# Rework of the update stage: bias and self term moved onto TensorE ahead of the aggregate, Gelu read straight from PSUM, packed gather buffer, reordered preparation

A Trainium2 kernel in raw Bass, reviewed for correctness before it was run.

## The reference

~~~python
import numpy as np
import jax
import jax.numpy as jnp
def _softmax(x, axis=-1):
    return jax.nn.softmax(x, axis=axis)
def _gelu(x):
    return jax.nn.gelu(x, approximate=True)
def _silu(x):
    return jax.nn.silu(x)
def _sigmoid(x):
    return jax.nn.sigmoid(x)
def _layernorm(x, axis=-1, eps=1e-05):
    m = jnp.mean(x, axis=axis, keepdims=True)
    v = jnp.var(x, axis=axis, keepdims=True)
    return (x - m) / jnp.sqrt(v + eps)
def _scatter_add(tgt, idx, src, axis=0):
    return tgt.at[idx].add(src)
def _segment_sum(src, seg, n):
    return jax.ops.segment_sum(src, seg, n)
kernel_name = 'mk_adj_resnorm_d1_adj_r2_6d6bda'
def setup_inputs(seed: int=0):
    np.random.seed(seed)
    _w = jnp.asarray
    def _rec_inputs():
        import jax
        import jax.numpy as jnp
        _gk = jax.random.key(seed)
        x = -0.003407 + 1.001 * jax.random.normal(jax.random.fold_in(_gk, 1), (1354, 128), jnp.float32)
        _w = (1.0 + jnp.arange(1354, dtype=jnp.float32)) ** (-0.5)
        _w = _w / _w.mean()
        _pij = jnp.clip(0.0014771 * _w[:, None] * _w[None, :], 0.0, 1.0)
        _a = jax.random.uniform(jax.random.fold_in(_gk, 2), (1354, 1354)) < _pij
        _a = jnp.logical_or(_a, jnp.swapaxes(_a, -1, -2))
        _a = jnp.logical_or(_a, jnp.eye(1354, dtype=bool))
        _af = _a.astype(jnp.float32)
        _af = _af * jax.random.uniform(jax.random.fold_in(_gk, 3), (1354, 1354), jnp.float32, 0.05, 1)
        adj = _af
        return (x, adj)
    x, adj = _rec_inputs()
    def _L0_gnn_setup():
        import jax, jax.numpy as jnp
        import numpy as np
        LN_EPS = 1e-05
        key = jax.random.key(seed)
        ks = jax.random.split(key, 6)
        N, D = (512, 128)
        return {'node_feats': jax.random.normal(ks[0], (N, D), dtype=jnp.float32), 'adj': jax.random.uniform(ks[1], (N, N), dtype=jnp.float32), 'msg_w': jax.random.normal(ks[2], (D, 2 * D), dtype=jnp.float32) * 0.05, 'msg_b': jax.random.normal(ks[3], (D,), dtype=jnp.float32) * 0.05, 'upd_w': jax.random.normal(ks[4], (D, 2 * D), dtype=jnp.float32) * 0.05, 'upd_b': jax.random.normal(ks[5], (D,), dtype=jnp.float32) * 0.05, 'ln_w': jnp.ones((D,), dtype=jnp.float32), 'ln_b': jnp.zeros((D,), dtype=jnp.float32)}
    _L0_gnn_all = _L0_gnn_setup()
    _L0_gnn_in = {k: v for k, v in _L0_gnn_all.items() if k in ('msg_w', 'msg_b', 'upd_w', 'upd_b', 'ln_w', 'ln_b')}
    del _L0_gnn_all
    return {'x': x, 'adj': adj, 'L0_gnn_msg_w': _L0_gnn_in['msg_w'], 'L0_gnn_msg_b': _L0_gnn_in['msg_b'], 'L0_gnn_upd_w': _L0_gnn_in['upd_w'], 'L0_gnn_upd_b': _L0_gnn_in['upd_b'], 'L0_gnn_ln_w': _L0_gnn_in['ln_w'], 'L0_gnn_ln_b': _L0_gnn_in['ln_b']}
def reference(x, adj, L0_gnn_msg_w, L0_gnn_msg_b, L0_gnn_upd_w, L0_gnn_upd_b, L0_gnn_ln_w, L0_gnn_ln_b):
    import jax
    import jax.numpy as jnp
    def _L0_gnn_ref(node_feats, adj, msg_w, msg_b, upd_w, upd_b, ln_w, ln_b):
        import jax, jax.numpy as jnp
        import numpy as np
        LN_EPS = 1e-05
        D = node_feats.shape[-1]
        s = node_feats @ msg_w[:, :D].T
        d = node_feats @ msg_w[:, D:].T
        messages = jax.nn.gelu(s[:, None, :] + d[None, :, :] + msg_b, approximate=False)
        aggregated = jnp.einsum('ijd,ij->id', messages, adj)
        combined = jnp.concatenate([node_feats, aggregated], axis=-1)
        new_feats = combined @ upd_w.T + upd_b
        h = jax.nn.gelu(new_feats, approximate=False) + node_feats
        mu = jnp.mean(h, axis=-1, keepdims=True)
        var = jnp.var(h, axis=-1, keepdims=True)
        return (h - mu) / jnp.sqrt(var + LN_EPS) * ln_w + ln_b
    x = _layernorm(x + _L0_gnn_ref(x, adj, L0_gnn_msg_w, L0_gnn_msg_b, L0_gnn_upd_w, L0_gnn_upd_b, L0_gnn_ln_w, L0_gnn_ln_b), axis=-1)
    return x
_drawn_inputs = setup_inputs
def setup_inputs(seed=0):
    import zlib
    import numpy as np
    out = dict(_drawn_inputs(seed))
    spreads = {'L0_gnn_ln_w': (1.0, 0.2), 'L0_gnn_ln_b': (0.0, 0.1)}
    factors = {'L0_gnn_msg_b': 3.884, 'L0_gnn_upd_b': 2.909}
    for name, (base, spread) in spreads.items():
        noise = np.random.default_rng([zlib.crc32(name.encode()), seed]).standard_normal(out[name].shape)
        drawn = base * np.exp(spread * noise) if base else spread * noise
        out[name] = jnp.asarray(drawn.astype(out[name].dtype))
    for name, factor in factors.items():
        out[name] = (out[name] * factor).astype(out[name].dtype)
    return out
~~~

## The kernel before

This version passed the check below.

Parts that the change does not touch are left out, as marked.

~~~python
from contextlib import ExitStack
import numpy as np
import concourse.bass as bass
from concourse import mybir
F32 = mybir.dt.float32
BF16 = mybir.dt.bfloat16
F16 = mybir.dt.float16
I32 = mybir.dt.int32
U32 = mybir.dt.uint32
ALU = mybir.AluOpType
ACT = mybir.ActivationFunctionType
AX = mybir.AxisListType
P = 128
BANK = 512
SLOTS = 8
LN_EPS = 1e-5
def layer(nc, x, adj, msg_w, msg_b, upd_w, upd_b, ln_w, ln_b, out):
    N, D = x.shape
    TILES = -(-N // P)
    FULL = N // P
    TAIL = N - FULL * P
    NP = TILES * P
    SEGS_OF_TILE = [4, 2] + [1] * (TILES - 2)
    TILE_OF_SEG = [t for t in range(TILES) for _ in range(SEGS_OF_TILE[t])]
    SEGS = len(TILE_OF_SEG)
    FIRST_SEG = [TILE_OF_SEG.index(t) for t in range(TILES)]
    SPLIT_TILES = 2
    NC = -(-N // 4) * 4
    BANKS = -(-NP // BANK)
    TPB = BANK // P
    THIRDS = [(0, -(-N // 3)), (-(-N // 3), 2 * -(-N // 3)), (2 * -(-N // 3), N)]
    STREAMS = 3
    CHUNK = 32
    MAX_CHUNKS = -(-N // CHUNK)
    SLOTS_OF_SEG = [7 if t == 1 or t == TILES - 3 or t == TILES - 1 else SLOTS for t in TILE_OF_SEG]
    FIRST_SLOT = [sum(SLOTS_OF_SEG[:seg]) for seg in range(SEGS + 1)]
    CUT = (SEGS_OF_TILE[0], SEGS - 1)
    PIECES = [(seg, lo, hi) for seg in range(SEGS)
              for lo, hi in (((0, 4), (4, SLOTS_OF_SEG[seg])) if seg in CUT else ((0, SLOTS_OF_SEG[seg]),))]
    SEG_END = [max(p for p in range(len(PIECES)) if PIECES[p][0] == seg) + 1 for seg in range(SEGS)]
    LANDED = [16 * sum(b - a for _, a, b in PIECES[p % STREAMS:p + 1:STREAMS]) for p in range(len(PIECES))]
    assert FIRST_SLOT[SEGS] * P <= TILES * NC
    HEAVY_AT = SEG_END[CUT[0]] - 1
    FILLED_BY_V = (2, 3)
    EARLY = 3
    UPDATES = [(0, 5), (5, 8), (8, 10), (10, 11)]
    NORMS = [(0, 5), (5, 8), (8, 10), (10, 11)]
    GROUP_END = [SEG_END[FIRST_SEG[b - 1] + SEGS_OF_TILE[b - 1] - 1] for _, b in UPDATES]
    NEW_BANK, _n = [], 0
    for a, b in UPDATES:
        NEW_BANK.append(_n)
        _n += -(-(b - a) // TPB)
    with ExitStack() as ctx:
        def sb(name, shape, dt):
            return ctx.enter_context(nc.sbuf_tensor(name, shape, dt))
        def pb(name, shape):
            return ctx.enter_context(nc.psum_tensor(name, shape, F32))
        def sem(name):
            return ctx.enter_context(nc.semaphore(name))
        xt = sb("xt", [P, TILES, D], F32)
        xT = sb("xT", [P, NP], F32)
        wm = sb("wm", [P, 2 * D], F32)
        wu = sb("wu", [P, 2 * D], F32)
        wT = sb("wT", [P, 4, D], F32)
        msgb_bc = sb("msgb_bc", [P, D], F32)
        updb_bc = sb("updb_bc", [P, D], F32)
        lnw_bc = sb("lnw_bc", [P, D], F32)
        lnb_bc = sb("lnb_bc", [P, D], F32)
        s_rows = sb("s_rows", [P, TILES, D], F32)
        d_rows = sb("d_rows", [P, TILES, D], F32)
        dT = sb("dT", [P, NP], F32)
        adj_sb = sb("adj_sb", [P, TILES, NC], F32)
        iota1 = sb("iota1", [P, NP], F32)
        ids = sb("ids", [P, TILES], F32)
        ident = sb("ident", [P, P], F32)
        identb = sb("identb", [P, P], BF16)
        below = sb("below", [P, P], F16)
        ones16 = sb("ones16", [P, P], F16)
        ones32 = sb("ones32", [P, TILES], F32)
        sel = sb("sel", [P, CHUNK], BF16)
        zerob = sb("zerob", [1, BANK], BF16)
        top_w = sb("top_w", [P, SEGS, SLOTS], F32)
        w_flat = top_w[:, :, :].rearrange("p s k -> p (s k)")
        top_j = sb("top_j", [P, SEGS * SLOTS], U32)
        g = sb("g", [P, SEGS, SLOTS, D], F32)
        diag = adj_sb[:, :, :].rearrange("p t n -> p (t n)")[:, 0:FIRST_SLOT[SEGS] * P].rearrange(
            "p (k q) -> p k q", q=P)
        nnz = sb("nnz", [P, TILES], F32)
        held = sb("held", [P, SEGS, SLOTS], F32)
        n_held = sb("n_held", [P, TILES], F32)
        heavy = sb("heavy", [P, TILES], F16)
# ... lines 92 to 127 left out
        small = pb("small", [P, BANK])
        def work(k):
            return work_ps[:, k * BANK:(k + 1) * BANK]
        table = nc.dram_tensor("d_table", (NP, D), F32, kind="Internal").ap()
# ... lines 132 to 183 left out
        prefilled_v = sem("prefilled_v")
        gelu_done = sem("gelu_done")
        diag_ready = sem("diag_ready")
        summed = sem("summed")
        aggS_ready = sem("aggS_ready")
        new_ps = sem("new_ps")
        new_part = sem("new_part")
        new_ready = sem("new_ready")
        act_done = sem("act_done")
        fin_step = sem("fin_step")
        var_ready = sem("var_ready")
        sd_ready = sem("sd_ready")
        out_ready = sem("out_ready")
        stored = sem("stored")
        block = ctx.enter_context(nc.Block())
        PREP_STEPS, SPLIT_STEPS = 5, 5
        @block.sync
        def _(sp):
            for k in range(BANKS):
                a, b = k * TPB, min((k + 1) * TPB, FULL)
                sp.dma_start(xt[:, a:b, :], x[a * P:b * P, :].rearrange("(t p) d -> p t d", p=P)).then_inc(x_in[k], 16)
            sp.wait_ge(x_pad, 1)
            sp.dma_start(xt[0:TAIL, FULL, :], x[FULL * P:N, :]).then_inc(xtail_in, 16)
            for t in range(SPLIT_TILES):
                sp.dma_start(adj_sb[:, t, 0:N], adj[t * P:(t + 1) * P, :]).then_inc(adj_head[t], 16)
            for k in range(BANKS):
                sp.wait_ge(d_ready, k + 1)
                a, b = k * TPB, min((k + 1) * TPB, TILES)
                sp.dma_start(table[a * P:b * P, :].rearrange("(t p) d -> p t d", p=P),
                             d_rows[:, a:b, :]).then_inc(table_out, 16)
            for u in range(STREAMS):
                t = SPLIT_TILES + u
                sp.dma_start(adj_sb[:, t, 0:N], adj[t * P:(t + 1) * P, :]).then_inc(adj_in[u], 16)
            with sp.Fori(1, 2) as i:
                for u in range(STREAMS):
                    t = i * STREAMS + SPLIT_TILES + u
                    sp.wait_ge(adj_in[u], i * 16)
                    sp.dma_start(adj_sb[:, bass.ds(t, 1), 0:N].rearrange("p o n -> p (o n)"),
                                 adj[bass.ds(t * P, P), :]).then_inc(adj_in[u], 16)
            for u in range(STREAMS):
                t = SPLIT_TILES + 2 * STREAMS + u
                rows = min(P, N - t * P)
                sp.wait_ge(adj_in[u], 32)
                if rows < P:
                    sp.wait_ge(adj_pad, 2)
                sp.dma_start(adj_sb[0:rows, t, 0:N], adj[t * P:t * P + rows, :]).then_inc(adj_in[u], 16)
            n_out = 0
            for k, (a, b) in enumerate(NORMS):
                sp.wait_ge(out_ready, k + 1)
                f = min(b, FULL)
                if a < f:
# ... lines 235 to 237 left out
                if b > FULL:
                    sp.dma_start(out[FULL * P:N, :], y[0:TAIL, FULL, :]).then_inc(stored, 16)
                    n_out += 1
            sp.wait_ge(stored, 16 * n_out)
        @block.gpsimd
        def _(pool):
            pool.iota(ids[:, :], [[P, TILES]], base=1, channel_multiplier=1,
                      allow_small_or_imprecise_dtypes=True).then_inc(consts, 1)
            for a, b in ((0, P), (P, NP)):
                pool.iota(iota1[:, a:b], [[1, b - a]], base=a + 1, channel_multiplier=0,
                          allow_small_or_imprecise_dtypes=True).then_inc(consts, 1)
            pool.wait_ge(table_out, 16 * BANKS)
            def gather(first, last):
                for p in range(first, last):
                    seg, lo, hi = PIECES[p]
                    u = p % STREAMS
                    pool.wait_ge(idx_ready, seg + 1)
                    if seg in FILLED_BY_V:
                        pool.wait_ge(prefilled_v, FILLED_BY_V.index(seg) + 1)
                    else:
                        pool.wait_ge(prefilled, seg + 1 - sum(n < seg for n in FILLED_BY_V))
                    if p >= STREAMS:
                        pool.wait_ge(g_in[u], LANDED[p - STREAMS])
                    for k in range(lo, hi):
                        n = seg * SLOTS + k
                        pool.indirect_dma_start(g[:, seg, k, :], None, table,
                                                bass.IndirectOffsetOnAxis(top_j[:, n:n + 1], 0),
                                                compute_op=ALU.add).then_inc(g_in[u], 16)
            gather(0, HEAVY_AT)
            pool.wait_ge(chunks_ready, 1)
            chunks = pool.value_load(counts[0:1, 0:1], min_val=1, max_val=MAX_CHUNKS)
            with pool.Fori(0, chunks) as c:
                pool.wait_ge(row_ix_ready, c + 1)
                pool.sem_inc(passed, 1)
                pool.indirect_dma_start(arow[:, :], None, adj,
                                        bass.IndirectOffsetOnAxis(row_ix[:, 0:1], 0)).then_inc(arow_in, 16)
            gather(HEAVY_AT, len(PIECES))
        @block.scalar
        def _(act):
            act.dma_start(wm[:, :], msg_w).then_inc(wm_in, 16)
            act.dma_start(wu[:, :], upd_w).then_inc(wu_in, 16)
            for row, vec in ((msgb_bc, msg_b), (updb_bc, upd_b), (lnw_bc, ln_w), (lnb_bc, ln_b)):
                act.dma_start(row[:, :], vec.partition_broadcast(P)).then_inc(vec_in, 16)
            for k in range(0, BANKS, 2):
                w = min(BANK, NP - k * BANK)
                act.wait_ge(xT_ps, k + 1)
                nc.scalar.copy(xT[:, k * BANK:k * BANK + w], work(k)[:, 0:w]).then_inc(xT_ready[k], 1)
            for k in range(BANKS):
                a, b = k * TPB, min((k + 1) * TPB, TILES)
                act.wait_ge(d_ps, k + 1)
                nc.scalar.copy(d_rows[:, a:b, :].rearrange("p t d -> p (t d)"),
                               aggp[:, a * P:b * P]).then_inc(d_ready, 1)
            act.preload_act_table(ACT.Gelu)
            def prefill(first, last):
                for seg in range(first, last):
                    t = TILE_OF_SEG[seg]
                    act.wait_ge(s_ready, t // TPB + 1)
                    nc.scalar.copy(g[:, seg, 0:SLOTS_OF_SEG[seg], :], s_rows[:, t, :].unsqueeze(1).broadcast_to(
                        [P, SLOTS_OF_SEG[seg], D])).then_inc(prefilled, 1)
            scratch = [msg[:, 0, :], msg[:, 1, :], y[:, :, :].rearrange("p t d -> p (t d)")[:, 0:N]]
            def count(u, n, col):
                act.wait_ge(abs_done, n + 1)
                nc.scalar.activation(scratch[u], scratch[u], ACT.Sign, accum_out=col).then_inc(nnz_ready, 1)
            prefill(0, 2)
# ... lines 302 to 306 left out
            for k in range(BANKS):
                w = min(BANK, NP - k * BANK)
                act.wait_ge(dT_ps, k + 1)
                nc.scalar.copy(dT[:, k * BANK:k * BANK + w],
                               aggp[:, k * BANK:k * BANK + w]).then_inc(dT_ready, 1)
            act.wait_ge(nnz_ready, SPLIT_TILES)
            with act.Fori(0, (TILES - SPLIT_TILES) // STREAMS) as i:
                for u in range(STREAMS + 1):
# ... lines 315 to 324 left out
                    if u > 0:
                        act.wait_ge(abs_done, t)
                        act.sem_inc(passed, 1)
                        nc.scalar.activation(scratch[u - 1], scratch[u - 1], ACT.Sign,
                                             accum_out=nnz[:, bass.ds(t - 1, 1)]).then_inc(nnz_ready, 1)
            def slots(first, last):
                for p in range(first, last):
                    seg, lo, hi = PIECES[p]
                    act.wait_ge(g_in[p % STREAMS], LANDED[p])
                    gs = g[:, seg, lo:hi, :].rearrange("p k d -> p (k d)")
                    nc.scalar.activation(gs, gs, ACT.Gelu).then_inc(gelu_done, 1)
            def prepare(c):
                act.wait_ge(sTh_ps, c + 1)
                nc.scalar.copy(sTh[:, :], small[:, P:P + CHUNK]).then_inc(sTh_ready, 1)
            def heavy_rows():
                chunks = act.value_load(counts[0:1, 0:1], min_val=1, max_val=MAX_CHUNKS)
                with act.Fori(0, chunks) as c:
                    second = slice(CHUNK, 2 * CHUNK)
                    act.wait_ge(parts_ready, c * SPLIT_STEPS + 2)
                    nc.scalar.copy(part[second, :], arow[second, :]).then_inc(part1_ready, 1)
                    act.wait_ge(sTh_ready, c + 1)
                    act.sem_inc(passed, 1)
# ... lines 347 to 357 left out
            def sums(k):
                a, b = UPDATES[k]
                act.wait_ge(summed, GROUP_END[k])
                nc.scalar.copy(aggS[:, a * P:b * P], aggp[:, a * P:b * P]).then_inc(aggS_ready, 1)
            def update(k):
                a, b = UPDATES[k]
                act.wait_ge(new_ready, k + 1)
                nc.scalar.activation(h[:, a:b, :], h[:, a:b, :], ACT.Gelu).then_inc(act_done, 1)
            def root(n):
                a, b = NORMS[n // 2]
                act.wait_ge(var_ready, n + 1)
                nc.scalar.activation(sd[:, a:b], var[:, a:b], ACT.Sqrt).then_inc(sd_ready, 1)
            prefill(FIRST_SEG[1], FIRST_SEG[1] + 3)
            slots(0, EARLY)
            prefill(FIRST_SEG[1] + 3, SEGS)
            prepare(0)
            act.wait_ge(nnz_ready, TILES)
            act.wait_ge(dT_ready, BANKS)
            act.wait_ge(chunks_ready, 1)
            slots(EARLY, HEAVY_AT)
# ... lines 378 to 414 left out
        def _(v):
            v.memset(xt[TAIL // 32 * 32:P, FULL, :], 0.0).then_inc(x_pad, 1)
            v.memset(adj_sb[:, :, N:NC], 0.0).then_inc(adj_pad, 1)
            v.memset(adj_sb[TAIL // 32 * 32:P, FULL, 0:N], 0.0).then_inc(adj_pad, 1)
            v.wait_ge(consts, 2)
            q1 = iota1[:, 0:P]
            v.tensor_scalar(ident[:, :], q1, ids[:, 0:1], None, ALU.is_equal).then_inc(masks, 1)
            v.tensor_scalar(identb[:, :], q1, ids[:, 0:1], None, ALU.is_equal).then_inc(masks, 1)
            v.tensor_scalar(below[:, :], q1, ids[:, 0:1], None, ALU.is_gt).then_inc(masks, 1)
            v.memset(ones16[:, :], 1.0).then_inc(masks, 1)
            v.memset(ones32[:, :], 1.0).then_inc(masks, 1)
            v.memset(zerob[:, :], 0.0).then_inc(masks, 1)
            v.tensor_scalar(chunk_start[:, :], iota1[0:1, 0:MAX_CHUNKS], -1.0, float(CHUNK), ALU.add, ALU.mult)\
             .then_inc(starts_ready, 1)
            v.tensor_scalar(pair_start[:, :], iota1[0:1, 0:CHUNK // 2], -1.0, 2.0, ALU.add, ALU.mult)\
             .then_inc(starts_ready, 1)
            v.wait_ge(masks, 2)
            v.tensor_tensor(sel[:, :], identb[:, 0:CHUNK], identb[:, CHUNK:2 * CHUNK], ALU.add).then_inc(sel_half, 1)
            v.wait_ge(sel_half, 1)
            v.tensor_tensor(sel[:, :], sel[:, :], identb[:, 2 * CHUNK:3 * CHUNK], ALU.add).then_inc(masks, 1)
            v.wait_ge(wT_ps, 1)
            v.tensor_copy(wT[:, 0:2, :].rearrange("p a d -> p (a d)"), work(3)[:, 0:2 * P]).then_inc(wT_ready, 1)
            v.wait_ge(xT_ps, 2)
            v.tensor_copy(xT[:, BANK:2 * BANK], work(1)).then_inc(xT_ready[1], 1)
            v.wait_ge(wT_ps, 2)
            v.tensor_copy(wT[:, 2:4, :].rearrange("p a d -> p (a d)"), work(3)[:, 2 * P:4 * P]).then_inc(wT_ready, 1)
            n_found = 0
            def segment(seg):
                t = TILE_OF_SEG[seg]
                parts, q = SEGS_OF_TILE[t], seg - FIRST_SEG[t]
                if parts == 1:
                    return adj_sb[:, t, :], 1, 0
                return adj_sb[:, t, :].rearrange("p (n q) -> p q n", q=parts)[:, q, :], parts, q
            def largest(seg):
                t = TILE_OF_SEG[seg]
# ... lines 450 to 457 left out
            def columns(seg):
# ... lines 459 to 463 left out
                if step == 1:
                    ins.then_inc(idx_ready, 1)
                else:
                    n_found += 1
                    ins.then_inc(found, 1)
                    v.wait_ge(found, n_found)
                    v.tensor_scalar(tj, tj, float(step), float(first), ALU.mult, ALU.add).then_inc(idx_ready, 1)
            v.wait_ge(adj_pad, 1)
            largest(0)
            for seg in range(SEGS):
# ... lines 474 to 477 left out
                if 0 <= k < BANKS:
                    a, b = k * TPB, min((k + 1) * TPB, TILES)
                    if k == 0:
                        v.wait_ge(vec_in, 64)
                    v.wait_ge(s_ps, k + 1)
                    v.tensor_tensor(s_rows[:, a:b, :],
                                    work(k)[:, 0:(b - a) * P].rearrange("p (t d) -> p t d", d=D),
                                    msgb_bc[:, :].unsqueeze(1).broadcast_to([P, b - a, D]),
                                    ALU.add).then_inc(s_ready, 1)
                if k == BANKS:
                    v.wait_ge(s_ready, 1)
                    for n in FILLED_BY_V:
                        v.tensor_copy(g[:, n, 0:SLOTS_OF_SEG[n], :], s_rows[:, TILE_OF_SEG[n], :].unsqueeze(1).broadcast_to(
                            [P, SLOTS_OF_SEG[n], D])).then_inc(prefilled_v, 1)
            v.wait_ge(idx_ready, SEGS)
            for seg in range(SEGS):
                if SLOTS_OF_SEG[seg] < SLOTS:
                    v.memset(top_w[:, seg, SLOTS_OF_SEG[seg]:SLOTS], 0.0).then_inc(cleared, 1)
            n_list = 0
            def link(ins):
                nonlocal n_list
                n_list += 1
                ins.then_inc(list_step, 1)
                v.wait_ge(list_step, n_list)
            v.wait_ge(cleared, sum(k < SLOTS for k in SLOTS_OF_SEG))
            link(v.tensor_scalar(held[:, :, :], top_w[:, :, :], 0.0, None, ALU.is_gt))
            for t in range(SPLIT_TILES):
                a, b = FIRST_SEG[t], FIRST_SEG[t] + SEGS_OF_TILE[t]
                v.tensor_reduce(n_held[:, t:t + 1], held[:, a:b, :].rearrange("p s k -> p (s k)"),
                                AX.X, ALU.add).then_inc(list_step, 1)
                n_list += 1
            link(v.tensor_reduce(n_held[:, SPLIT_TILES:TILES], held[:, FIRST_SEG[SPLIT_TILES]:SEGS, :],
# ... lines 510 to 513 left out
            for t in range(SPLIT_TILES):
                tw = top_w[:, FIRST_SEG[t]:FIRST_SEG[t] + SEGS_OF_TILE[t], :]
                v.tensor_scalar(tw, tw, light[:, t:t + 1], None, ALU.mult).then_inc(list_step, 1)
                n_list += 1
            v.wait_ge(heavy_ready, 1)
# ... lines 519 to 521 left out
            link(v.tensor_tensor_scan(upto[:, :], ones32[:, :], total, 0.0, ALU.mult, ALU.add))
            v.tensor_scalar(over[:, :], chunk_start[:, :], upto[0:1, TILES - 1:TILES], None, ALU.is_lt).then_inc(list_step, 1)
            n_list += 1
            v.tensor_copy(left[:, :], upto[0:1, TILES - 1:TILES]).then_inc(list_step, 1)
            n_list += 1
            link(v.tensor_tensor(place[:, :], upto[:, :], total, ALU.subtract))
            v.tensor_reduce(n_chunks[:, :], over[:, :], AX.X, ALU.add).then_inc(list_step, 1)
            n_list += 1
            link(v.scalar_tensor_tensor(place[:, :], place[:, :], 1.0, within, ALU.add, ALU.add))
            v.tensor_scalar(counts[0:1, 0:1], n_chunks[:, :], 1.0, None, ALU.max).then_inc(chunks_ready, 1)
            link(v.tensor_tensor(place[:, :], place[:, :], heavy[:, :], ALU.mult))
            v.wait_ge(s_ready, BANKS)
            v.wait_ge(consts, 3)
            for k in range(3):
                v.sem_inc(third_used[k], 2)
            def prepare(c):
# ... lines 538 to 544 left out
                v.tensor_tensor(picked[:, :, :], pick[:, :, :],
                                ids[:, :].unsqueeze(2).broadcast_to([P, TILES, CHUNK]), ALU.mult).then_inc(chunk_step, 1)
                v.wait_ge(chunk_step, base + 2)
                v.tensor_reduce(id_sum[:, :], picked[:, :, :].rearrange("p t q -> p q t"),
                                AX.X, ALU.add).then_inc(id_summed, 1)
                v.wait_ge(id_summed, c + 1)
                v.tensor_copy(id_rep[:, :, :], id_sum[:, :].unsqueeze(1).broadcast_to(
                    [P, P // CHUNK, CHUNK])).then_inc(id_rep_ready, 1)
                v.tensor_scalar(place[:, :], place[:, :], -float(CHUNK), None, ALU.add).then_inc(chunk_step, 1)
                v.tensor_scalar(pair_in[:, :], pair_start[:, :], left[0:1, 0:1], None, ALU.is_lt).then_inc(pair_step, 1)
                v.wait_ge(pair_step, c * 3 + 1)
                v.tensor_scalar(left[:, :], left[:, :], -float(CHUNK), None, ALU.add).then_inc(pair_step, 1)
                v.tensor_reduce(pairs_f[:, :], pair_in[:, :], AX.X, ALU.add).then_inc(pair_step, 1)
                v.wait_ge(pair_step, c * 3 + 3)
                v.tensor_scalar(counts[0:1, 1:2], pairs_f[:, :], 1.0, None, ALU.max).then_inc(chunk_step, 1)
                v.wait_ge(ids_ps, c + 1)
                v.tensor_copy(row_id[:, :], small[:, 40:41]).then_inc(chunk_step, 1)
                v.tensor_scalar(row_ix[:, :], small[:, 40:41], -1.0, 0.0, ALU.add, ALU.max).then_inc(row_ix_ready, 1)
            def heavy_rows():
                chunks = v.value_load(counts[0:1, 0:1], min_val=1, max_val=MAX_CHUNKS)
                with v.Fori(0, chunks) as c:
# ... lines 566 to 592 left out
                    for k in range(3):
                        v.wait_ge(third_used[k], c * CHUNK + pairs * 2 + 2)
                    v.tensor_tensor(aggh[:, :], sum3[:, 0, :], sum3[:, 1, :], ALU.add).then_inc(two_summed, 1)
                    v.wait_ge(two_summed, c + 1)
                    v.tensor_tensor(aggh[:, :], aggh[:, :], sum3[:, 2, :], ALU.add).then_inc(aggh_ready, 1)
                    v.wait_ge(agghT_ps, c + 1)
                    v.tensor_copy(agghT[:, :], small[0:CHUNK, 2 * P:3 * P]).then_inc(agghT_ready, 1)
# ... lines 600 to 609 left out
            n_fin = 0
            def flink(ins, wait=True):
                nonlocal n_fin
                n_fin += 1
                ins.then_inc(fin_step, 1)
                if wait:
                    v.wait_ge(fin_step, n_fin)
            def norm_stats(src, a, b, n):
                for t in range(a, b):
                    flink(v.bn_stats(stats[:, t, :], src[:, t, :]), wait=t == b - 1)
                for t in range(a, b):
                    flink(v.bn_aggr(mv[:, t, :], stats[:, t, :]), wait=t == b - 1)
                v.tensor_scalar(var[:, a:b], mv[:, a:b, 1], LN_EPS, None, ALU.add).then_inc(var_ready, 1)
                v.wait_ge(sd_ready, n + 1)
                flink(v.reciprocal(rstd[:, a:b], sd[:, a:b]))
            def update(k):
                a, b = UPDATES[k]
                v.wait_ge(new_ps, k + 1)
                for lo in range(0, b - a, TPB):
                    m = min(TPB, b - a - lo)
                    bank = work((NEW_BANK[k] + lo // TPB) % 4)
                    v.tensor_tensor(h[:, a + lo:a + lo + m, :],
                                    bank[:, 0:m * P].rearrange("p (t d) -> p t d", d=D),
                                    updb_bc[:, :].unsqueeze(1).broadcast_to([P, m, D]),
                                    ALU.add).then_inc(new_part, 1)
                v.wait_ge(new_part, NEW_BANK[k] + -(-(b - a) // TPB))
                v.sem_inc(new_ready, 1)
            def norms(k):
                a, b = NORMS[k]
                n = b - a
                for m, (lo, hi) in enumerate(UPDATES):
                    if a <= lo < b:
                        v.wait_ge(act_done, m + 1)
                        flink(v.tensor_tensor(h[:, lo:hi, :], h[:, lo:hi, :], xt[:, lo:hi, :], ALU.add))
                norm_stats(h, a, b, 2 * k)
                for t in range(a, b):
                    flink(v.tensor_scalar(y[:, t, :], h[:, t, :], mv[:, t, 0:1], rstd[:, t:t + 1],
                                          ALU.subtract, ALU.mult), wait=t == b - 1)
                flink(v.tensor_tensor(y[:, a:b, :], y[:, a:b, :],
# ... lines 649 to 655 left out
            prepare(0)
            tw = top_w[:, FIRST_SEG[SPLIT_TILES]:SEGS, :]
            link(v.tensor_tensor(tw, tw, light[:, SPLIT_TILES:TILES].unsqueeze(2).broadcast_to(
                [P, TILES - SPLIT_TILES, SLOTS]), ALU.mult))
            v.wait_ge(chunks_ready, 1)
            diags(0, EARLY)
            heavy_rows()
            diags(EARLY, SEGS)
            v.tensor_tensor(xb[:, :, :], xt[:, :, :], lnb_bc[:, :].unsqueeze(1).broadcast_to([P, TILES, D]),
                            ALU.add).then_inc(xb_done, 1)
            v.wait_ge(xb_done, 1)
            update(0)
            norms(0)
            update(1)
            norms(1)
            update(2)
            norms(2)
            update(3)
            norms(3)
        @block.tensor
        def _(pe):
            pe.wait_ge(masks, 1)
            def transpose_w(n):
                src = (wm, wu)[n]
                pe.wait_ge((wm_in, wu_in)[n], 16)
                for m in range(2):
                    ins = pe.transpose(work(3)[:, (2 * n + m) * P:(2 * n + m + 1) * P], src[:, m * D:(m + 1) * D],
                                       ident[:, :])
                ins.then_inc(wT_ps, 1)
            def transpose_x(k):
                a, b = k * TPB, min((k + 1) * TPB, TILES)
# ... lines 687 to 689 left out
                for t in range(a, b):
                    ins = pe.transpose(work(k)[:, (t - a) * P:(t - a + 1) * P], xt[:, t, :], ident[:, :])
                ins.then_inc(xT_ps, 1)
            def features(n, k, dst, done):
                pe.wait_ge(wT_ready, 1)
                pe.wait_ge(xT_ready[k], 1)
                a, b = k * TPB, min((k + 1) * TPB, TILES)
                for t in range(a, b):
                    ins = pe.matmul(dst[:, (t - a) * P:(t - a + 1) * P], xT[:, t * P:(t + 1) * P], wT[:, n, :],
                                    start=True, stop=True)
                ins.then_inc(done, 1)
            transpose_x(0)
            transpose_w(0)
            transpose_x(1)
            features(1, 0, aggp[:, 0:BANK], d_ps)
            transpose_x(2)
            transpose_w(1)
            for k in range(1, BANKS):
                features(1, k, aggp[:, k * BANK:(k + 1) * BANK], d_ps)
            for k in range(BANKS):
                features(0, k, work(k), s_ps)
            for k in range(BANKS):
                w = min(BANK, NP - k * BANK)
                pe.wait_ge(d_ready, k + 1)
                pe.matmul(aggp[:, k * BANK:k * BANK + w], wT[:, 1, :], xT[:, k * BANK:k * BANK + w],
                          start=True, stop=True).then_inc(dT_ps, 1)
            pe.wait_ge(masks, 7)
            for k in range(BANKS):
                pe.wait_ge(dT_ready, k + 1)
                ins = pe.matmul(aggp[:, k * BANK:(k + 1) * BANK], zerob[0:1, 0:P], zerob[0:1, :],
                                start=True, stop=False, skip_group_check=True)
            ins.then_inc(agg_ready, 1)
            pe.wait_ge(heavy_ready, 1)
            pe.matmul(small[:, 0:TILES], below[:, :], heavy[:, :], start=True, stop=True)
            pe.matmul(small[:, 16:16 + TILES], ones16[:, :], heavy[:, :], start=True, stop=True)\
              .then_inc(places_ps, 1)
            pe.wait_ge(s_ready, BANKS)
            def prepare(c):
                pe.wait_ge(id_rep_ready, c + 1)
                pe.matmul(small[:, 40:41], id_rep[:, :, :].rearrange("p a q -> p (a q)"),
                          ones32[:, 0:1], start=True, stop=True).then_inc(ids_ps, 1)
                pe.wait_ge(row_ix_ready, c + 1)
                for t in range(TILES):
                    ins = pe.matmul(small[:, P:P + CHUNK], s_rows[:, t, :], pick[:, t, :],
                                    start=(t == 0), stop=(t == TILES - 1))
                ins.then_inc(sTh_ps, 1)
            def heavy_rows():
                pe.wait_ge(chunks_ready, 1)
                chunks = pe.value_load(counts[0:1, 0:1], min_val=1, max_val=MAX_CHUNKS)
                with pe.Fori(0, chunks) as c:
# ... lines 740 to 742 left out
                    with pe.Fori(0, pairs) as q:
                        for e in range(2):
                            r = q * 2 + e
                            for k, (lo, hi) in enumerate(THIRDS):
                                pe.wait_ge(third_used[k], c * CHUNK + r + 2)
                                pe.matmul(work(k)[:, 0:hi - lo], sel[:, bass.ds(r, 1)].broadcast_to([P, P]),
                                          part[:, lo:hi], start=True, stop=True).then_inc(row_ps[k], 1)
                    pe.wait_ge(aggh_ready, c + 1)
                    pe.transpose(small[0:CHUNK, 2 * P:3 * P], aggh[:, :], ident[:, :]).then_inc(agghT_ps, 1)
                    pe.wait_ge(agghT_ready, c + 1)
                    pe.wait_ge(spread_ready, c + 1)
                    for k in range(BANKS):
                        w = min(BANK, NP - k * BANK)
                        ins = pe.matmul(aggp[:, k * BANK:k * BANK + w], agghT[:, :], spread[:, k * BANK:k * BANK + w],
                                        start=False, stop=False, skip_group_check=True)
                    ins.then_inc(agg_ready, 1)
                    with pe.If(c + 1 < chunks):
                        prepare(c + 1)
                    pe.end_ifs()
            def slots(first, last):
                for p in range(first, last):
                    seg, lo, hi = PIECES[p]
                    t = TILE_OF_SEG[seg]
                    pe.wait_ge(gelu_done, p + 1)
                    pe.wait_ge(diag_ready, seg + 1)
                    for k in range(lo, hi):
                        ins = pe.matmul(aggp[:, t * P:(t + 1) * P], g[:, seg, k, :], diag[:, FIRST_SLOT[seg] + k, :],
                                        start=False, stop=(k == hi - 1), skip_group_check=True)
                    ins.then_inc(summed, 1)
            def new_features(k):
                a, b = UPDATES[k]
                pe.wait_ge(aggS_ready, k + 1)
                for n in range(b - a):
                    t = a + n
                    bank = NEW_BANK[k] + n // TPB
                    if n % TPB == 0 and bank >= 4:
                        users = [m for m in range(k) if NEW_BANK[m] <= bank - 4]
                        pe.wait_ge(new_ready, users[-1] + 1)
                    o = work(bank % 4)[:, (n % TPB) * P:(n % TPB + 1) * P]
                    pe.matmul(o, aggS[:, t * P:(t + 1) * P], wT[:, 3, :], start=True, stop=False)
                    ins = pe.matmul(o, xT[:, t * P:(t + 1) * P], wT[:, 2, :], start=False, stop=True)
                ins.then_inc(new_ps, 1)
            prepare(0)
            slots(0, EARLY)
            heavy_rows()
            slots(EARLY, GROUP_END[0])
            new_features(0)
            slots(GROUP_END[0], GROUP_END[1])
            new_features(1)
            slots(GROUP_END[1], GROUP_END[2])
            new_features(2)
            slots(GROUP_END[2], GROUP_END[3])
            new_features(3)
_INS = ['x', 'adj', 'L0_gnn_msg_w', 'L0_gnn_msg_b', 'L0_gnn_upd_w', 'L0_gnn_upd_b', 'L0_gnn_ln_w', 'L0_gnn_ln_b']
def kernel(**inputs):
    import concourse.bacc as _bacc
    from concourse.bass_utils import run_bass_kernel_spmd as _run
    nc = _bacc.Bacc("TRN2", target_bir_lowering=False, num_devices=1)
    arrays, args = {}, []
    for name in _INS:
        a = np.ascontiguousarray(inputs[name])
        arrays[f"in_{name}_dram"] = a
        args.append(nc.dram_tensor(f"in_{name}_dram", a.shape, mybir.dt.from_np(a.dtype), kind="ExternalInput").ap())
    shape = inputs["x"].shape
    out = nc.dram_tensor("out_0_dram", shape, F32, kind="ExternalOutput").ap()
# ... lines 808 to 811 left out
~~~

## The change

The change shortens the tail of the kernel. TensorE adds `upd_b` with a one-row matmul and computes the `x` half of the update before it waits for `aggS_ready`, so only the aggregate half remains after it. ScalarE then applies Gelu directly from PSUM into `h`, which removes a VectorE pass and two semaphores. The gather buffer `g` is packed to 116 slots, the vector loads move to the SP queue, and the second weight copy and `xb` move to quieter points.

~~~diff
--- before.py
+++ after.py
@@ -41,16 +41,17 @@
     LANDED = [16 * sum(b - a for _, a, b in PIECES[p % STREAMS:p + 1:STREAMS]) for p in range(len(PIECES))]
     assert FIRST_SLOT[SEGS] * P <= TILES * NC
     HEAVY_AT = SEG_END[CUT[0]] - 1
     FILLED_BY_V = (2, 3)
-    EARLY = 3
+    EARLY = 2
     UPDATES = [(0, 5), (5, 8), (8, 10), (10, 11)]
     NORMS = [(0, 5), (5, 8), (8, 10), (10, 11)]
     GROUP_END = [SEG_END[FIRST_SEG[b - 1] + SEGS_OF_TILE[b - 1] - 1] for _, b in UPDATES]
     NEW_BANK, _n = [], 0
     for a, b in UPDATES:
         NEW_BANK.append(_n)
         _n += -(-(b - a) // TPB)
+    NEW_BANK.append(_n)
     with ExitStack() as ctx:
         def sb(name, shape, dt):
             return ctx.enter_context(nc.sbuf_tensor(name, shape, dt))
         def pb(name, shape):
@@ -62,9 +63,9 @@
         wm = sb("wm", [P, 2 * D], F32)
         wu = sb("wu", [P, 2 * D], F32)
         wT = sb("wT", [P, 4, D], F32)
         msgb_bc = sb("msgb_bc", [P, D], F32)
-        updb_bc = sb("updb_bc", [P, D], F32)
+        updb = sb("updb", [1, D], F32)
         lnw_bc = sb("lnw_bc", [P, D], F32)
         lnb_bc = sb("lnb_bc", [P, D], F32)
         s_rows = sb("s_rows", [P, TILES, D], F32)
         d_rows = sb("d_rows", [P, TILES, D], F32)
@@ -76,14 +77,15 @@
         identb = sb("identb", [P, P], BF16)
         below = sb("below", [P, P], F16)
         ones16 = sb("ones16", [P, P], F16)
         ones32 = sb("ones32", [P, TILES], F32)
+        ones_row = sb("ones_row", [1, P], F32)
         sel = sb("sel", [P, CHUNK], BF16)
         zerob = sb("zerob", [1, BANK], BF16)
         top_w = sb("top_w", [P, SEGS, SLOTS], F32)
         w_flat = top_w[:, :, :].rearrange("p s k -> p (s k)")
         top_j = sb("top_j", [P, SEGS * SLOTS], U32)
-        g = sb("g", [P, SEGS, SLOTS, D], F32)
+        g = sb("g", [P, FIRST_SLOT[SEGS], D], F32)
         diag = adj_sb[:, :, :].rearrange("p t n -> p (t n)")[:, 0:FIRST_SLOT[SEGS] * P].rearrange(
             "p (k q) -> p k q", q=P)
         nnz = sb("nnz", [P, TILES], F32)
         held = sb("held", [P, SEGS, SLOTS], F32)
@@ -186,10 +188,8 @@
         diag_ready = sem("diag_ready")
         summed = sem("summed")
         aggS_ready = sem("aggS_ready")
         new_ps = sem("new_ps")
-        new_part = sem("new_part")
-        new_ready = sem("new_ready")
         act_done = sem("act_done")
         fin_step = sem("fin_step")
         var_ready = sem("var_ready")
         sd_ready = sem("sd_ready")
@@ -205,8 +205,11 @@
             sp.wait_ge(x_pad, 1)
             sp.dma_start(xt[0:TAIL, FULL, :], x[FULL * P:N, :]).then_inc(xtail_in, 16)
             for t in range(SPLIT_TILES):
                 sp.dma_start(adj_sb[:, t, 0:N], adj[t * P:(t + 1) * P, :]).then_inc(adj_head[t], 16)
+            for row, vec in ((msgb_bc, msg_b), (lnw_bc, ln_w), (lnb_bc, ln_b)):
+                sp.dma_start(row[:, :], vec.partition_broadcast(P)).then_inc(vec_in, 16)
+            sp.dma_start(updb[:, :], upd_b.partition_broadcast(1)).then_inc(vec_in, 16)
             for k in range(BANKS):
                 sp.wait_ge(d_ready, k + 1)
                 a, b = k * TPB, min((k + 1) * TPB, TILES)
                 sp.dma_start(table[a * P:b * P, :].rearrange("(t p) d -> p t d", p=P),
@@ -259,9 +262,9 @@
                     if p >= STREAMS:
                         pool.wait_ge(g_in[u], LANDED[p - STREAMS])
                     for k in range(lo, hi):
                         n = seg * SLOTS + k
-                        pool.indirect_dma_start(g[:, seg, k, :], None, table,
+                        pool.indirect_dma_start(g[:, FIRST_SLOT[seg] + k, :], None, table,
                                                 bass.IndirectOffsetOnAxis(top_j[:, n:n + 1], 0),
                                                 compute_op=ALU.add).then_inc(g_in[u], 16)
             gather(0, HEAVY_AT)
             pool.wait_ge(chunks_ready, 1)
@@ -275,10 +278,8 @@
         @block.scalar
         def _(act):
             act.dma_start(wm[:, :], msg_w).then_inc(wm_in, 16)
             act.dma_start(wu[:, :], upd_w).then_inc(wu_in, 16)
-            for row, vec in ((msgb_bc, msg_b), (updb_bc, upd_b), (lnw_bc, ln_w), (lnb_bc, ln_b)):
-                act.dma_start(row[:, :], vec.partition_broadcast(P)).then_inc(vec_in, 16)
             for k in range(0, BANKS, 2):
                 w = min(BANK, NP - k * BANK)
                 act.wait_ge(xT_ps, k + 1)
                 nc.scalar.copy(xT[:, k * BANK:k * BANK + w], work(k)[:, 0:w]).then_inc(xT_ready[k], 1)
@@ -291,9 +292,9 @@
             def prefill(first, last):
                 for seg in range(first, last):
                     t = TILE_OF_SEG[seg]
                     act.wait_ge(s_ready, t // TPB + 1)
-                    nc.scalar.copy(g[:, seg, 0:SLOTS_OF_SEG[seg], :], s_rows[:, t, :].unsqueeze(1).broadcast_to(
+                    nc.scalar.copy(g[:, FIRST_SLOT[seg]:FIRST_SLOT[seg + 1], :], s_rows[:, t, :].unsqueeze(1).broadcast_to(
                         [P, SLOTS_OF_SEG[seg], D])).then_inc(prefilled, 1)
             scratch = [msg[:, 0, :], msg[:, 1, :], y[:, :, :].rearrange("p t d -> p (t d)")[:, 0:N]]
             def count(u, n, col):
                 act.wait_ge(abs_done, n + 1)
@@ -330,9 +331,9 @@
             def slots(first, last):
                 for p in range(first, last):
                     seg, lo, hi = PIECES[p]
                     act.wait_ge(g_in[p % STREAMS], LANDED[p])
-                    gs = g[:, seg, lo:hi, :].rearrange("p k d -> p (k d)")
+                    gs = g[:, FIRST_SLOT[seg] + lo:FIRST_SLOT[seg] + hi, :].rearrange("p k d -> p (k d)")
                     nc.scalar.activation(gs, gs, ACT.Gelu).then_inc(gelu_done, 1)
             def prepare(c):
                 act.wait_ge(sTh_ps, c + 1)
                 nc.scalar.copy(sTh[:, :], small[:, P:P + CHUNK]).then_inc(sTh_ready, 1)
@@ -360,10 +361,14 @@
                 act.wait_ge(summed, GROUP_END[k])
                 nc.scalar.copy(aggS[:, a * P:b * P], aggp[:, a * P:b * P]).then_inc(aggS_ready, 1)
             def update(k):
                 a, b = UPDATES[k]
-                act.wait_ge(new_ready, k + 1)
-                nc.scalar.activation(h[:, a:b, :], h[:, a:b, :], ACT.Gelu).then_inc(act_done, 1)
+                act.wait_ge(new_ps, k + 1)
+                for lo in range(0, b - a, TPB):
+                    m = min(TPB, b - a - lo)
+                    bank = work((NEW_BANK[k] + lo // TPB) % 4)
+                    nc.scalar.activation(h[:, a + lo:a + lo + m, :].rearrange("p t d -> p (t d)"), bank[:, 0:m * P],
+                                         ACT.Gelu).then_inc(act_done, 1)
             def root(n):
                 a, b = NORMS[n // 2]
                 act.wait_ge(var_ready, n + 1)
                 nc.scalar.activation(sd[:, a:b], var[:, a:b], ACT.Sqrt).then_inc(sd_ready, 1)
@@ -422,8 +427,9 @@
             v.tensor_scalar(identb[:, :], q1, ids[:, 0:1], None, ALU.is_equal).then_inc(masks, 1)
             v.tensor_scalar(below[:, :], q1, ids[:, 0:1], None, ALU.is_gt).then_inc(masks, 1)
             v.memset(ones16[:, :], 1.0).then_inc(masks, 1)
             v.memset(ones32[:, :], 1.0).then_inc(masks, 1)
+            v.memset(ones_row[:, :], 1.0).then_inc(masks, 1)
             v.memset(zerob[:, :], 0.0).then_inc(masks, 1)
             v.tensor_scalar(chunk_start[:, :], iota1[0:1, 0:MAX_CHUNKS], -1.0, float(CHUNK), ALU.add, ALU.mult)\
              .then_inc(starts_ready, 1)
             v.tensor_scalar(pair_start[:, :], iota1[0:1, 0:CHUNK // 2], -1.0, 2.0, ALU.add, ALU.mult)\
@@ -435,10 +441,8 @@
             v.wait_ge(wT_ps, 1)
             v.tensor_copy(wT[:, 0:2, :].rearrange("p a d -> p (a d)"), work(3)[:, 0:2 * P]).then_inc(wT_ready, 1)
             v.wait_ge(xT_ps, 2)
             v.tensor_copy(xT[:, BANK:2 * BANK], work(1)).then_inc(xT_ready[1], 1)
-            v.wait_ge(wT_ps, 2)
-            v.tensor_copy(wT[:, 2:4, :].rearrange("p a d -> p (a d)"), work(3)[:, 2 * P:4 * P]).then_inc(wT_ready, 1)
             n_found = 0
             def segment(seg):
                 t = TILE_OF_SEG[seg]
                 parts, q = SEGS_OF_TILE[t], seg - FIRST_SEG[t]
@@ -484,11 +488,15 @@
                                     work(k)[:, 0:(b - a) * P].rearrange("p (t d) -> p t d", d=D),
                                     msgb_bc[:, :].unsqueeze(1).broadcast_to([P, b - a, D]),
                                     ALU.add).then_inc(s_ready, 1)
                 if k == BANKS:
+                    v.wait_ge(wT_ps, 2)
+                    v.tensor_copy(wT[:, 2:4, :].rearrange("p a d -> p (a d)"),
+                                  work(3)[:, 2 * P:4 * P]).then_inc(wT_ready, 1)
+                if k == BANKS:
                     v.wait_ge(s_ready, 1)
                     for n in FILLED_BY_V:
-                        v.tensor_copy(g[:, n, 0:SLOTS_OF_SEG[n], :], s_rows[:, TILE_OF_SEG[n], :].unsqueeze(1).broadcast_to(
+                        v.tensor_copy(g[:, FIRST_SLOT[n]:FIRST_SLOT[n + 1], :], s_rows[:, TILE_OF_SEG[n], :].unsqueeze(1).broadcast_to(
                             [P, SLOTS_OF_SEG[n], D])).then_inc(prefilled_v, 1)
             v.wait_ge(idx_ready, SEGS)
             for seg in range(SEGS):
                 if SLOTS_OF_SEG[seg] < SLOTS:
@@ -621,26 +629,14 @@
                     flink(v.bn_aggr(mv[:, t, :], stats[:, t, :]), wait=t == b - 1)
                 v.tensor_scalar(var[:, a:b], mv[:, a:b, 1], LN_EPS, None, ALU.add).then_inc(var_ready, 1)
                 v.wait_ge(sd_ready, n + 1)
                 flink(v.reciprocal(rstd[:, a:b], sd[:, a:b]))
-            def update(k):
-                a, b = UPDATES[k]
-                v.wait_ge(new_ps, k + 1)
-                for lo in range(0, b - a, TPB):
-                    m = min(TPB, b - a - lo)
-                    bank = work((NEW_BANK[k] + lo // TPB) % 4)
-                    v.tensor_tensor(h[:, a + lo:a + lo + m, :],
-                                    bank[:, 0:m * P].rearrange("p (t d) -> p t d", d=D),
-                                    updb_bc[:, :].unsqueeze(1).broadcast_to([P, m, D]),
-                                    ALU.add).then_inc(new_part, 1)
-                v.wait_ge(new_part, NEW_BANK[k] + -(-(b - a) // TPB))
-                v.sem_inc(new_ready, 1)
             def norms(k):
                 a, b = NORMS[k]
                 n = b - a
                 for m, (lo, hi) in enumerate(UPDATES):
                     if a <= lo < b:
-                        v.wait_ge(act_done, m + 1)
+                        v.wait_ge(act_done, NEW_BANK[m + 1])
                         flink(v.tensor_tensor(h[:, lo:hi, :], h[:, lo:hi, :], xt[:, lo:hi, :], ALU.add))
                 norm_stats(h, a, b, 2 * k)
                 for t in range(a, b):
                     flink(v.tensor_scalar(y[:, t, :], h[:, t, :], mv[:, t, 0:1], rstd[:, t:t + 1],
@@ -658,20 +654,16 @@
             link(v.tensor_tensor(tw, tw, light[:, SPLIT_TILES:TILES].unsqueeze(2).broadcast_to(
                 [P, TILES - SPLIT_TILES, SLOTS]), ALU.mult))
             v.wait_ge(chunks_ready, 1)
             diags(0, EARLY)
+            v.tensor_tensor(xb[:, :, :], xt[:, :, :], lnb_bc[:, :].unsqueeze(1).broadcast_to([P, TILES, D]),
+                            ALU.add).then_inc(xb_done, 1)
             heavy_rows()
             diags(EARLY, SEGS)
-            v.tensor_tensor(xb[:, :, :], xt[:, :, :], lnb_bc[:, :].unsqueeze(1).broadcast_to([P, TILES, D]),
-                            ALU.add).then_inc(xb_done, 1)
             v.wait_ge(xb_done, 1)
-            update(0)
             norms(0)
-            update(1)
             norms(1)
-            update(2)
             norms(2)
-            update(3)
             norms(3)
         @block.tensor
         def _(pe):
             pe.wait_ge(masks, 1)
@@ -699,22 +691,21 @@
                                     start=True, stop=True)
                 ins.then_inc(done, 1)
             transpose_x(0)
             transpose_w(0)
-            transpose_x(1)
-            features(1, 0, aggp[:, 0:BANK], d_ps)
-            transpose_x(2)
+            for k in range(1, BANKS):
+                transpose_x(k)
+            for k in range(BANKS):
+                features(1, k, aggp[:, k * BANK:(k + 1) * BANK], d_ps)
             transpose_w(1)
-            for k in range(1, BANKS):
-                features(1, k, aggp[:, k * BANK:(k + 1) * BANK], d_ps)
             for k in range(BANKS):
                 features(0, k, work(k), s_ps)
             for k in range(BANKS):
                 w = min(BANK, NP - k * BANK)
                 pe.wait_ge(d_ready, k + 1)
                 pe.matmul(aggp[:, k * BANK:k * BANK + w], wT[:, 1, :], xT[:, k * BANK:k * BANK + w],
                           start=True, stop=True).then_inc(dT_ps, 1)
-            pe.wait_ge(masks, 7)
+            pe.wait_ge(masks, 8)
             for k in range(BANKS):
                 pe.wait_ge(dT_ready, k + 1)
                 ins = pe.matmul(aggp[:, k * BANK:(k + 1) * BANK], zerob[0:1, 0:P], zerob[0:1, :],
                                 start=True, stop=False, skip_group_check=True)
@@ -765,35 +756,48 @@
                     t = TILE_OF_SEG[seg]
                     pe.wait_ge(gelu_done, p + 1)
                     pe.wait_ge(diag_ready, seg + 1)
                     for k in range(lo, hi):
-                        ins = pe.matmul(aggp[:, t * P:(t + 1) * P], g[:, seg, k, :], diag[:, FIRST_SLOT[seg] + k, :],
+                        ins = pe.matmul(aggp[:, t * P:(t + 1) * P], g[:, FIRST_SLOT[seg] + k, :], diag[:, FIRST_SLOT[seg] + k, :],
                                         start=False, stop=(k == hi - 1), skip_group_check=True)
                     ins.then_inc(summed, 1)
-            def new_features(k):
-                a, b = UPDATES[k]
+            def place_of(t, k):
+                n = t - UPDATES[k][0]
+                return work((NEW_BANK[k] + n // TPB) % 4)[:, (n % TPB) * P:(n % TPB + 1) * P]
+            def new_start(k):
+                if NEW_BANK[k + 1] > 4:
+                    pe.wait_ge(act_done, NEW_BANK[k + 1] - 4)
+                for t in range(*UPDATES[k]):
+                    pe.matmul(place_of(t, k), ones_row[0:1, :], updb[0:1, :], start=True, stop=False,
+                              skip_group_check=True)
+                    pe.matmul(place_of(t, k), xT[:, t * P:(t + 1) * P], wT[:, 2, :], start=False, stop=False,
+                              skip_group_check=True)
+            def new_end(k):
                 pe.wait_ge(aggS_ready, k + 1)
-                for n in range(b - a):
-                    t = a + n
-                    bank = NEW_BANK[k] + n // TPB
-                    if n % TPB == 0 and bank >= 4:
-                        users = [m for m in range(k) if NEW_BANK[m] <= bank - 4]
-                        pe.wait_ge(new_ready, users[-1] + 1)
-                    o = work(bank % 4)[:, (n % TPB) * P:(n % TPB + 1) * P]
-                    pe.matmul(o, aggS[:, t * P:(t + 1) * P], wT[:, 3, :], start=True, stop=False)
-                    ins = pe.matmul(o, xT[:, t * P:(t + 1) * P], wT[:, 2, :], start=False, stop=True)
+                for t in range(*UPDATES[k]):
+                    ins = pe.matmul(place_of(t, k), aggS[:, t * P:(t + 1) * P], wT[:, 3, :], start=False, stop=True,
+                                    skip_group_check=True)
                 ins.then_inc(new_ps, 1)
             prepare(0)
             slots(0, EARLY)
             heavy_rows()
+            pe.wait_ge(wT_ready, 2)
+            pe.wait_ge(vec_in, 64)
             slots(EARLY, GROUP_END[0])
-            new_features(0)
-            slots(GROUP_END[0], GROUP_END[1])
-            new_features(1)
-            slots(GROUP_END[1], GROUP_END[2])
-            new_features(2)
-            slots(GROUP_END[2], GROUP_END[3])
-            new_features(3)
+            new_start(0)
+            new_end(0)
+            slots(GROUP_END[0], GROUP_END[1] - 1)
+            new_start(1)
+            slots(GROUP_END[1] - 1, GROUP_END[1])
+            new_end(1)
+            slots(GROUP_END[1], GROUP_END[2] - 1)
+            new_start(2)
+            slots(GROUP_END[2] - 1, GROUP_END[2])
+            new_end(2)
+            slots(GROUP_END[2], GROUP_END[3] - 1)
+            new_start(3)
+            slots(GROUP_END[3] - 1, GROUP_END[3])
+            new_end(3)
 _INS = ['x', 'adj', 'L0_gnn_msg_w', 'L0_gnn_msg_b', 'L0_gnn_upd_w', 'L0_gnn_upd_b', 'L0_gnn_ln_w', 'L0_gnn_ln_b']
 def kernel(**inputs):
     import concourse.bacc as _bacc
     from concourse.bass_utils import run_bass_kernel_spmd as _run
~~~

## The check

The check is the build for the chip, then a run in the instruction-level simulator with its race detector on. The run must end, and the outputs must be finite and agree with the reference within bounds. The ways it can end:

A. it passes
B. a data race: two accesses to the same memory (SBUF, PSUM or DRAM) that nothing orders, a PSUM bank conflict among them
C. a semaphore race: a wait that different increments can meet, or an increment or clear that is not ordered with a wait and can change what the wait sees
D. deadlock or hang: instructions wait on each other for ever, whether the build finds the cycle, the simulator stops, or the run times out
E. NaN or inf turns up in an output or on the way
F. wrong values: finite, but they differ from the reference by more than the check allows
G. a read of memory that was never written or still holds another tile's data, or an access out of bounds
H. the build refuses the kernel: no space, an operand or instruction that the hardware rules do not allow, or a check of the builder such as low-precision accumulation
I. the chip stops the program with an error

## The review, before the run

Numbers used: TILES 11, SEGS 15, 17 pieces, 116 slots, GROUP_END = [10, 13, 15, 17], NEW_BANK = [0, 2, 3, 4, 5].

**PSUM accumulation in `new_start` / `new_end` (least trusted).** The old `new_features` opened and closed each tile's group with two adjacent matmuls. Now `new_start(k)` loops over the tiles. Each gets a bias matmul with `start=True, stop=False` and then the `xT` matmul with `start=False`. Only after the whole loop does `new_end(k)` add `aggS @ wT[:, 3]` with `start=False`.

`place_of` packs up to four tiles into one bank. The Trainium skill's PSUM page says a `start=True` matmul clears the written bits of the whole 2 KiB bank on the quadrants it writes, not only its own columns. Here all four quadrants are written.

For group 0, tiles 0 to 3 lie in bank 0:
- Tile 0 receives bias and x, and its bits are set.
- Tile 1's `start=True` then clears tile 0's bits, tile 2's clears tile 1's, and tile 3's clears tile 2's. The data stays in place.
- In `new_end(0)` the `start=False` matmul finds clear bits on tiles 0, 1 and 2, so it overwrites them. Only tile 3 accumulates.

Tile 4 is alone in bank 1 and survives. In group 1 (bank 2) tiles 5 and 6 lose their partial sum. In group 2 (bank 3) tile 8 does. Tile 10 is alone.

So 6 tiles, 768 of 1354 rows, get `new_feats` without `x @ W_x + b`. The missing x term has standard deviation about sqrt(128)·0.05 ≈ 0.57, plus a bias of about 0.15. That is far above rounding, and the values stay finite. `skip_group_check=True` on these matmuls suppresses the check's objection. The `aggp` path avoids the problem with one bank-wide `zerob` start and `start=False` afterwards; `new_start` does not.

**Reuse of the work banks.** Groups 0 to 2 use banks 0–1, 2 and 3; group 3 returns to bank 0. `pe.wait_ge(act_done, NEW_BANK[k + 1] - 4)` waits for 1, which is the Gelu of bank 0. The heavy-row readers of `work(0..2)` are closed through `third_used` and `aggh_ready`. Bank 3 is closed by `pe.wait_ge(wT_ready, 2)`. Safe.

**`act_done` counts.** ACT increments 2, 1, 1, 1. VectorE waits for `NEW_BANK[m + 1]` = 2, 3, 4, 5. Correct.

**Deadlock.** PE's `new_start(3)` now needs ACT's `update(0)` before piece 16 is summed, so ACT must issue `update(0)` before `sums(3)`. That order is in lines not shown. The small decreasing groups suggest early updates, so the risk is modest.

**`aggp` bank sharing.** `sums(0)` reads tile 4 in bank 1, where tile 5 is accumulated next. `new_end(0)` waits for `aggS_ready` before the next `slots`, so this is ordered. The later groups follow the same pattern.

**Preparation order.** `transpose_w(1)` follows `features(1, ...)`, which waits `wT_ready` 1, so VectorE's read of the first half of `work(3)` is over. The later copy waits `wT_ps` 2, which PE issues before `s_ps`. There is no cycle.

**`masks`.** `ones_row` is sixth, `zerob` seventh and `sel` eighth, and PE now waits for 8. Earlier counts keep their meaning.

**`vec_in`.** Four DMAs of 16 are waited for only at 64, by VectorE and by PE. `updb` is [1, D], matching the K=1 matmul with `ones_row`.

**`g`.** All shown writers and readers use `FIRST_SLOT[seg] + k`. Segments are disjoint, and `top_j` keeps `seg * SLOTS + k` in its own layout. Space shrinks overall.

**EARLY = 2.** It changes ACT, VectorE and PE alike. Segments 0 to 3 are one piece each, so segment and piece indices agree.

**`xb` before `heavy_rows`.** `lnb_bc` is covered by `vec_in` and `xt` by `s_ps`. It is safe unless `xb` shares storage in an unseen line.

**`h`.** ACT now writes it after `new_ps`. VectorE touches the same tiles only after `act_done`.

Chances: A 14%, B 5%, C 2%, D 7%, E 1%, F 65%, G 2%, H 3%, I 1%.

Forecast: F.

## The result

The version gave wrong values.

~~~text
output 0 (1354, 128): relative error 1.296e-01 (under 2e-2 is asked for); farthest at (109, 31): -0.5659435391426086 for 0.871138870716095
~~~

## The repair

A later version passed the same check. Against the failing version:

~~~diff
--- before.py
+++ after.py
@@ -760,21 +760,25 @@
                         ins = pe.matmul(aggp[:, t * P:(t + 1) * P], g[:, FIRST_SLOT[seg] + k, :], diag[:, FIRST_SLOT[seg] + k, :],
                                         start=False, stop=(k == hi - 1), skip_group_check=True)
                     ins.then_inc(summed, 1)
             def place_of(t, k):
                 n = t - UPDATES[k][0]
                 return work((NEW_BANK[k] + n // TPB) % 4)[:, (n % TPB) * P:(n % TPB + 1) * P]
             def new_start(k):
                 if NEW_BANK[k + 1] > 4:
                     pe.wait_ge(act_done, NEW_BANK[k + 1] - 4)
-                for t in range(*UPDATES[k]):
-                    pe.matmul(place_of(t, k), ones_row[0:1, :], updb[0:1, :], start=True, stop=False,
-                              skip_group_check=True)
+                a, b = UPDATES[k]
+                for lo in range(0, b - a, TPB):
+                    m = min(TPB, b - a - lo)
+                    pe.matmul(work((NEW_BANK[k] + lo // TPB) % 4)[:, 0:m * P], ones_row[0:1, :],
+                              updb[0:1, :].unsqueeze(1).broadcast_to([1, m, D]),
+                              start=True, stop=False, skip_group_check=True)
+                for t in range(a, b):
                     pe.matmul(place_of(t, k), xT[:, t * P:(t + 1) * P], wT[:, 2, :], start=False, stop=False,
                               skip_group_check=True)
             def new_end(k):
                 pe.wait_ge(aggS_ready, k + 1)
                 for t in range(*UPDATES[k]):
                     ins = pe.matmul(place_of(t, k), aggS[:, t * P:(t + 1) * P], wT[:, 3, :], start=False, stop=True,
                                     skip_group_check=True)
                 ins.then_inc(new_ps, 1)
             prepare(0)
~~~

## Why

The fault is in `new_start(k)` together with `place_of`. The loop `for t in range(*UPDATES[k])` issues, per tile, a bias matmul with `start=True, stop=False` and then the `xT` matmul with `start=False`. `place_of` puts up to TPB = 4 tiles into one PSUM bank, each in its own 128 columns. All these groups stay open until `new_end(k)` adds the aggregate half with `start=False`.

The Trainium skill's PSUM page says what a starting matmul does on trn2. It clears the written bits of the whole 2 KiB bank on the quadrants it writes, and leaves the data. A later matmul without the start flag then overwrites where the bit is clear. Every output here spans 128 partitions, so all four quadrants are cleared.

Counted out for group 0, tiles 0 to 3 in bank 0:

- Tile 0: the bias starts and x is added, so its bits are set and its partial sum is right.
- Tile 1: its `start=True` clears the bits of all 512 columns, tile 0's included. Then tile 1's own bits are set.
- Tiles 2 and 3 do the same to the tiles before them.
- When `new_end(0)` runs, only tile 3's bits are set. Tiles 0, 1 and 2 are overwritten with `aggS @ wT[:, 3]`, and their bias and x half are lost.

Tile 4 is alone in bank 1. By the same count tiles 5 and 6 are damaged in bank 2 and tile 8 in bank 3, while tiles 7, 9 and 10 survive. That is 6 × 128 = 768 rows. They go through Gelu, residual and both normalisations with a finite but wrong input.

The tool's farthest point, (109, 31), is row 109, in tile 0, which is one of the damaged tiles. The relative error is 1.296e-01 against the limit of 2e-2, which is consistent with a lost addend in part of the rows.

The version before was safe although it also packed four tiles into a bank. Its `new_features` closed each tile with `start=False, stop=True` directly after its `start=True` matmul. The next tile's start then cleared bits that nothing used again.

The repair changes only `new_start`. One bias matmul per bank now covers `[:, 0:m * P]`, with `updb[0:1, :].unsqueeze(1).broadcast_to([1, m, D])` as its moving operand. So each bank gets exactly one `start=True` per group that uses it: bank 0 with m = 4, bank 1 with m = 1, bank 2 with m = 3, bank 3 with m = 2, and bank 0 again with m = 1 for group 3. It sets the bits of every column in use, and every later x and aggregate matmul accumulates.

This cures the arithmetic. It does not quiet the check: `skip_group_check=True` was there before and remains, and the comparison with the reference now passes. The names `a, b` are only convenience. The wait on `act_done`, `place_of` and `new_end` are unchanged; the fault is mended without touching them.

The tool names a single position. It does not show that tiles 1, 2, 5, 6 and 8 were wrong or that tiles 3, 4, 7, 9 and 10 were right; that split rests on the bit rule. What the check would have said without `skip_group_check=True` is not run.

## On a chip

It would do the same harm on a chip. The Trainium skill's PSUM page reports this as measured on trn2: a second starting matmul in the same bank and quadrant makes the first group's next matmul overwrite its partial sum, and no error is raised.

## The review in hindsight

The review named the cause and the letter. The deciding step was to leave the tile's own column slice and ask what else lies in its bank while its group is open: "Tile 1's `start=True` then clears tile 0's bits, tile 2's clears tile 1's". Counting `NEW_BANK` and the tiles per bank then gave the damaged set, and the reported row 109 lies in it. The comparison with the `zerob` start on `aggp` also pointed at the form of the repair: one start over the whole bank, then only accumulation.

One statement goes further than the code shows. "`skip_group_check=True` on these matmuls suppresses the check's objection" takes it that the check would have objected. The argument's name makes an objection of the check likely, but no run without it is shown, and the forecast did not need it.

## What to carry to other kernels

When a change splits an accumulation so that its last matmul comes later, list every `start=True` issued to the same PSUM bank and quadrants in between; disjoint columns do not protect the open sums. Packing several outputs into one bank and the same quadrants avoids this fault while each group's last matmul is issued before the next group's start, and meets it once groups there that each have their own `start=True` are open together. Where groups must be open together, one remedy is the repair's: let the first matmul issued to the bank be the one with `start=True` and let it cover every column in use, as the broadcast bias does, and issue all the others with `start=False`.
